# A change to a kernel

A Trainium2 kernel in raw Bass. Each change is traced through the code before it is run; then its result is given, and at the end why.

## The inputs

From the reference program:

~~~python
kernel_name = 'mk_decoder_postln_d1_seqx_r8_2929b8'
~~~

The reference program's inputs, by name, type and shape:

~~~text
x: float32 [2, 256, 128]
ctx_512: float32 [2, 512, 64]
L0_attn_Wq: float32 [128, 128]
L0_attn_bq: float32 [128]
L0_attn_Wk: float32 [8, 128]
L0_attn_Wv: float32 [8, 128]
L0_attn_bv: float32 [8]
L0_attn_Wo: float32 [128, 128]
L0_attn_bo: float32 [128]
L0_xattn_Wk: float32 [128, 128]
L0_xattn_bk: float32 [128]
L0_xattn_Wq: float32 [128, 128]
L0_xattn_bq: float32 [128]
L0_xattn_Wv: float32 [128, 128]
L0_xattn_bv: float32 [128]
L0_xattn_Wck: float32 [64, 128]
L0_xattn_bck: float32 [128]
L0_xattn_Wcq: float32 [128, 128]
L0_xattn_bcq: float32 [128]
L0_xattn_Wcv: float32 [64, 128]
L0_xattn_bcv: float32 [128]
L0_xattn_Wp: float32 [128, 128]
L0_xattn_bp: float32 [128]
L0_ffn_Wg: float32 [8, 128]
L0_ffn_W1: float32 [8, 512, 128]
L0_ffn_b1: float32 [8, 512]
L0_ffn_Wo: float32 [128, 256]
L0_ffn_bo: float32 [128]
~~~

## The kernel

This version passes the check below. Parts that the changes do not touch are left out, as marked.

~~~python
from contextlib import ExitStack
import numpy as np
import concourse.bass as bass
from concourse import mybir
F32 = mybir.dt.float32
BF16 = mybir.dt.bfloat16
U32 = mybir.dt.uint32
ALU = mybir.AluOpType
ACT = mybir.ActivationFunctionType
AX = mybir.AxisListType
P = 128
B, T, C, H, D = 2, 256, 128, 16, 8
TC, CC = 512, 64
E, HF = 8, 256
N = B * T
QT = T // P
SCALE = float(D) ** -0.5
EPS_LN = 1e-5
EPS_TOP = 1e-9
NEG = -1.0e30
HALF = 64
MROW = 48
VD = D + 1
VW = 32
TERMS = ((0, 0), (0, 1), (1, 0), (1, 1), (2, 0), (0, 2))
TERM_RUNS = (((0, 0, 2, 1), (0, 5, 1, 1), (1, 2, 2, 1), (2, 4, 1, 1)),
             ((0, 0, 3, 2), (1, 1, 2, 2), (2, 5, 1, 1)))
PAIRS = H // 2
EVICT = {"kA": "act", "qA": "act", "qB": "act", "kB": "dve", "qC": "act", "kC": "act"}
NPT = 8
CROSS_ORDER = ("BC", "CB")
NROW = 4
FIRST_W1 = 4
COSTS = {"SA": (0.43, 0.62), "SB": (0.25, 0.5), "SC": (0.22, 0.62), "MS": (0.0, 0.95), "MT": (0.15, 0.33),
# ... lines 35 to 37 left out
SHIFT = 3.4
PARTS = {"qB": 2.0, "kB": 3.0, "qC": 4.4}
LEAD = 21.96
URGENCY = {"S": (1.12, 0.8), "U": (1.05, 0.61), "PV self": 0.6, "PV cross": 0.72, "RS": 1.5, "RS kC": -0.5, "PA": 0.5, "KC": 0.9, "F": 0.09, "VC": -0.5, "GT": -3.34, "OUT": -3.34}
FIRST_SELF = 1.0
FIRST_EXPERTS = 0.5
def plan():
    groups = [(p, b, g) for b in range(B) for p in "A" for g in range(2)]
    groups += [(p, b, g) for b in range(B) for p in CROSS_ORDER[b] for g in range(2)]
    scores, shifts, probs, values = [], [], [], []
    for p, b, g in groups:
        tiles = range(QT) if p == "C" else (None,)
        scores += [("S", p, b, g, h, qt) for h in range(8) for qt in tiles] + [("MS", p, b, g)]
# ... lines 51 to 105 left out
    done, free_at, used = {}, {"pe": 0.0, "dve": 0.0, "act": 0.0}, {"w": [0.0, 0.0], "t": [0.0, 0.0], "m": [0.0], "y": [0.0]}
# ... lines 107 to 127 left out
    def urgency(s, t):
        if s[0] in ("U", "PV") and s[1:3] == ("A", 0):
            return FIRST_SELF
        if s[0] in ("S", "MS"):
            return URGENCY["S"][0 if free_at["dve"] - t < 0.8 else 1]
        if s[0] == "U":
            return URGENCY["U"][0 if free_at["act"] - t < 0.6 else 1]
        if s[0] == "RS":
            return URGENCY["RS kC" if s[1] == "kC" else "RS"]
        if s[0] == "PV":
            return URGENCY["PV self" if s[1] == "A" else "PV cross"]
        return URGENCY.get(s[0], 1.0) + (FIRST_EXPERTS if s[:2] == ("F", 0) else 0.0)
# ... lines 140 to 167 left out
        done[s] = last_of[n] = end
        out.append(s)
    return out
def build(nc, packs, out):
# ... lines 172 to 181 left out
    with ExitStack() as stack:
        def sb(name, shape, dt=F32):
            return stack.enter_context(nc.sbuf_tensor(name, shape, dt))
        def ps(name, shape):
            return stack.enter_context(nc.psum_tensor(name, shape, F32))
        def sem(name):
            return stack.enter_context(nc.semaphore(name))
        ident = sb("ident", [P, P])
        ident_bf = sb("ident_bf", [P, P], BF16)
        ident_32 = sb("ident_32", [P, 32], BF16)
        sel = sb("sel", [P, 2, 2, 3, P], BF16)
        row_ones = sb("row_ones", [P, 3])
        tri_q, tri_k = sb("tri_q", [P, P], BF16), sb("tri_k", [P, P], BF16)
        at_q, at_k = sb("at_q", [P, 2, P], BF16), sb("at_k", [P, 2, P], BF16)
# ... lines 196 to 215 left out
        q_stack = {p: sb(f"q_stack_{p}", [P, PAIRS, N], BF16) for p in "ABC"}
        k_stack_a = sb("k_stack_a", [P, N], BF16)
        k_stack_b = sb("k_stack_b", [P, PAIRS, N], BF16)
        k_stack_c = sb("k_stack_c", [P, PAIRS, B * TC], BF16)
# ... lines 220 to 222 left out
        parts_of = {k: sb(f"part_{k}", [P, 3, N], BF16) for k in ("qA", "kA", "qB", "kB", "qC")}
        left = {k: sb(f"left_{k}", [P, N]) for k in "qk"}
        part_c = sb("part_c", [P, 3, B * TC], BF16)
        val_c = sb("val_c", [P, B * TC])
        b1_stack = sb("b1_stack", [P, 2 * HF], BF16)
        NMB = len(mb_of)
        mneg = sb("mneg", [P, NMB, 3, 8])
        mpart = sb("mpart", [P, NMB, QT, 2, 3, 4], BF16)
        mrow = sb("mrow", [24, NROW, T], BF16)
        probs = sb("probs", [P, NPT, 1024])
        y_sb = sb("y_sb", [P, 8, 512])
# ... lines 234 to 241 left out
        x1 = sb("x1", [P, N // P, C])
        x2 = x1
        b1_sb = sb("b1_sb", [E, 2 * HF])
        b1_part = sb("b1_part", [E, 3, 2 * HF], BF16)
        warm, zero = sb("warm", [P, 1]), sb("zero", [P, 1])
        gate = sb("gate", [P, B, 11, QT, 8])
        gate_i = sb("gate_i", [P, B, QT, 8], U32)
        tanh_b = sb("tanh_b", [P, 4, HF])
# ... lines 250 to 257 left out
        ld_first, ld_second, ld_ctx, ld_rest, ld_row, ld_b1, ld_w1 = map(
            sem, ("ld_first", "ld_second", "ld_ctx", "ld_rest", "ld_row", "ld_b1", "ld_w1"))
        s_ident, s_ident_bf, s_sel, s_rows, s_mask, s_small, s_bsel = map(
            sem, ("ident_made", "ident_bf_made", "selectors_made", "row_ones_made", "masks_made", "small_made", "bias_sel_made"))
        cleared = {k: sem(f"cleared_{k}") for k in ("vA", "vB", "vC", "b1")}
        chain_pool, chain_dve = sem("chain_pool"), sem("chain_dve")
        s_bias, s_warm = sem("bias_scaled"), sem("warm_made")
        s_parts = {k: sem(f"parts_{k}") for k in (
            "qA0", "kA0", "qA1", "kA1", "qB0", "kB0", "qC0", "qB1", "kB1", "qC1", "kC", "b1")}
        s_b1 = sem("b1_stacked")
        s_mpart = sem("max_parts")
        s_shift = [sem(f"shift_{n}") for n in range(NMB)]
        s_pv = sem("pv_done")
# ... lines 271 to 276 left out
        def wait_full(eng, name):
            r, k = filled[name]
            eng.wait_ge(full[r], k + 1)
            return region[r]
        def emptied(ins, name):
            ins.then_inc(free[filled[name][0]], 1)
        def wait_emptied(eng, name):
            r, k = filled[name]
            eng.wait_ge(free[r], k + 1)
        def y_slot(part, b, g):
            return y_sb[:, {"A": 2 * b, "B": 4 - 4 * b, "C": 6 - 4 * b}[part] + g, :]
        def words(t):
            return t.bitcast(F32)
        def rows_of(head):
            return slice(HALF * (head % 2), HALF * (head % 2) + HALF)
        def stacked(s):
            _, name, b = s[:3]
            if name == "kA":
                return k_stack_a[:, b * T:(b + 1) * T]
            if name == "kC":
                g, j = s[3:]
                return k_stack_c[:, 4 * g + j:4 * g + j + 3:2, b * TC:(b + 1) * TC]
            dst = k_stack_b if name == "kB" else q_stack[name[1]]
            return dst[:, 4 * s[3]:4 * s[3] + 4, b * T:(b + 1) * T]
        def restacked(s, o):
            if s[1] == "kA":
                return o[:, 0:T]
            return o[:].rearrange("p (n q) -> p n q", n=2 if s[1] == "kC" else 4)
        def head_values(v):
            return v[:, 0:H * VD].rearrange("p (h w) -> p h w", w=VD)[:, :, 0:D]
        @block.tensor
        def _(pe):
            def take(r, name):
                if fills[r]:
                    pe.wait_ge(free[r], fills[r])
                filled[name] = (r, fills[r])
                fills[r] += 1
                return region[r]
            def give(ins, name):
                ins.then_inc(full[filled[name][0]], 1)
            turn = {"w": 0, "t": 0}
            def ring(kind, name):
                r = f"{kind}{turn[kind] % 2}"
                turn[kind] += 1
                return take(r, name)
            def select(o, cols, side, j, r, group, values):
                rows = slice(32 * group, 32 * group + 32)
                return nc.tensor.matmul(o[:, cols], sel[rows, side, j, r, :], values[rows, :], start=(r == 0), stop=(r == 2))
# ... lines 325 to 329 left out
            for s in steps:
                kind = s[0]
                if kind == "S":
                    _, part, b, g, h, qt = s
                    head = 8 * g + h
                    if h == 0 and not qt:
                        wait_emptied(pe, ("RS", "q" + part, b, g))
                        if part == "A":
                            wait_emptied(pe, ("RS", "kA", b))
# ... lines 339 to 341 left out
                        else:
                            for j in range(2):
                                wait_emptied(pe, ("RS", "kC", b, g, j))
                    o = ring("w", s)
                    half, pair = rows_of(head), head // 2
                    q, q0 = q_stack[part][half, pair, :], b * T
                    if part == "A":
                        for i in range(QT):
                            last = nc.tensor.matmul(o[:, i * T:(i + 1) * T], q[:, q0 + i * P:q0 + (i + 1) * P],
                                                    k_stack_a[half, q0:q0 + T], start=True, stop=True)
                    elif part == "B":
                        k = k_stack_b[half, pair, :]
                        nc.tensor.matmul(o[:, 0:P], q[:, q0:q0 + P], k[:, q0:q0 + P], start=True, stop=False)
                        for i in range(2):
                            nc.tensor.matmul(o[:, i * HALF:(i + 1) * HALF], at_q[half, i, :], tri_q[half, i * HALF:(i + 1) * HALF],
                                             start=False, stop=(i == 1))
                        nc.tensor.matmul(o[:, P:3 * P], q[:, q0 + P:q0 + T], k[:, q0:q0 + T], start=True, stop=False)
                        for i in range(2):
                            c0 = 2 * P + i * HALF
                            last = nc.tensor.matmul(o[:, c0:c0 + HALF], at_q[half, i, :], tri_q[half, i * HALF:(i + 1) * HALF],
                                                    start=False, stop=(i == 1))
                    else:
                        last = nc.tensor.matmul(o[:], q[:, q0 + qt * P:q0 + (qt + 1) * P],
                                                k_stack_c[half, pair, b * TC:(b + 1) * TC], start=True, stop=True)
# ... lines 366 to 426 left out
                elif kind == "U":
# ... lines 428 to 431 left out
                    if part == "A":
                        for kt in range(2):
                            for i in range(2):
                                c0 = i * 512 + kt * T
                                half = rows_of(i)
                                last = nc.tensor.matmul(o[:, c0:c0 + T], k_stack_a[half, q0 + kt * P:q0 + (kt + 1) * P],
                                                        q_stack[part][half, 4 * g + j, q0:q0 + T], start=True, stop=True)
                    elif part == "B":
                        pair = 4 * g + 2 * hh + j // 2
                        for i in range(2):
                            half = rows_of(i)
                            nc.tensor.matmul(o[:, i * 512:i * 512 + T], k_stack_b[half, pair, q0:q0 + P],
                                             q_stack[part][half, pair, q0:q0 + T], start=True, stop=False)
                        for n in range(2):
                            for i in range(2):
                                half = rows_of(i)
                                c0 = i * 512 + n * HALF
                                nc.tensor.matmul(o[:, c0:c0 + HALF], at_k[half, n, :], tri_k[half, n * HALF:(n + 1) * HALF],
                                                 start=False, stop=(n == 1))
                        for i in range(2):
                            half = rows_of(i)
                            c0 = i * 512 + T
                            nc.tensor.matmul(o[:, c0:c0 + P], k_stack_b[half, pair, q0 + P:q0 + T],
                                             q_stack[part][half, pair, q0 + P:q0 + T], start=True, stop=False)
                        for n in range(2):
                            for i in range(2):
                                half = rows_of(i)
                                c0 = i * 512 + T + n * HALF
                                last = nc.tensor.matmul(o[:, c0:c0 + HALF], at_k[half, n, :], tri_k[half, n * HALF:(n + 1) * HALF],
                                                        start=False, stop=(n == 1))
                    else:
                        pair = 4 * g + 2 * hh + j % 2
                        for n in range(2):
                            for i in range(2):
                                half = rows_of(i)
                                c0 = i * 512 + n * T
                                k0 = b * TC + (2 * (j // 2) + n) * P
                                last = nc.tensor.matmul(o[:, c0:c0 + T], k_stack_c[half, pair, k0:k0 + P],
                                                        q_stack[part][half, pair, q0:q0 + T], start=True, stop=True)
                    give(last, s)
                elif kind == "PV":
# ... lines 473 to 481 left out
                    for j in range(4):
# ... lines 483 to 489 left out
                        elif part == "B":
                            u = unit_of[("B", b, g, hh, j // 2 * 2)] % NPT
                            cols = slice(hh * T + kt * P, (hh + 1) * T)
                            c0 = (j % 2) * 512 + kt * T
                            v, p = v_b[:, 2 * b + kt, v_cols], probs[:, u, c0:c0 + T - kt * P]
                        else:
                            u = unit_of[("C", b, g, hh, kt // 2 * 2 + j // 2)] % NPT
                            cols = slice(hh * T, (hh + 1) * T)
                            c0 = (j % 2) * 512 + (kt % 2) * T
# ... lines 499 to 590 left out
        def _(dve):
            V = nc.vector
            linked = [0]
            def link(ins):
                linked[0] += 1
                ins.then_inc(chain_dve, 1)
                dve.wait_ge(chain_dve, linked[0])
            def split(name, b, o, scale):
                cols = slice(b * T, (b + 1) * T)
                dve.wait_ge(s_parts[f"{name}{b}"], 1)
                return V.scalar_tensor_tensor(out=left[name[0]][:, cols], in0=o, scalar=scale, in1=parts_of[name][:, 0, cols],
                                              op0=ALU.mult, op1=ALU.subtract)
            def split_low(name, b, bias):
                cols = slice(b * T, (b + 1) * T)
                done, rest_of = s_parts[f"{name}{b}"], left[name[0]][:, cols]
                V.tensor_scalar(parts_of[name][:, 1, cols], rest_of, bias, None, ALU.add).then_inc(done, 1)
                dve.wait_ge(done, 2)
                V.scalar_tensor_tensor(out=parts_of[name][:, 2, cols], in0=rest_of, scalar=bias, in1=parts_of[name][:, 1, cols],
                                       op0=ALU.add, op1=ALU.subtract).then_inc(done, 1)
            def variance(tiles):
                for i in tiles:
                    ins = V.bn_stats(stats[:, i, :], z[:, i, :])
                link(ins)
                for i in tiles:
                    ins = V.bn_aggr(mv[:, i, :], stats[:, i, :])
                ins.then_inc(s_var, 1)
            def norm(tiles, n, dst):
                dve.wait_ge(s_rstd, n + 1)
                for i in tiles:
                    ins = V.tensor_scalar(dst[:, i, :], z[:, i, :], mv[:, i, 0:1], rstd[:, n, i:i + 1],
                                          ALU.subtract, ALU.mult)
                return ins
# ... lines 623 to 644 left out
            def split_self(b):
                emptied(split("qA", b, wait_full(dve, ("qA", b))[:, 0:T], SCALE), ("qA", b))
                wait_emptied(dve, ("qA", b))
                split_low("qA", b, bias_col[:, 0:1])
                emptied(split("kA", b, wait_full(dve, ("kA", b))[:, 0:T], 1.0), ("kA", b))
                wait_emptied(dve, ("kA", b))
                split_low("kA", b, zero[:])
            split_self(0)
            n_norm = 0
            for s in steps:
                kind = s[0]
                if kind == "S":
# ... lines 657 to 660 left out
                    if part == "A":
                        dst, src = mneg[:, mb, 0:2, place], o[:].rearrange("p (a k) -> p a k", a=2)
# ... lines 663 to 668 left out
                elif kind == "MS":
                    mb = mb_of[s[1:4]]
                    wait_emptied(dve, last_s)
                    if s[1] == "B":
                        link(V.tensor_tensor(mneg[:, mb, 1, :], mneg[:, mb, 1, :], mneg[:, mb, 2, :], ALU.min))
                    rest_of = mneg[:, mb, 0:2, :].rearrange("p a (i n) -> p a i n", i=2)
# ... lines 675 to 687 left out
                elif kind == "RS" and EVICT[s[1]] == "dve":
                    o = restacked(s, wait_full(dve, s))
                    dve.wait_ge(s_rows, 1)
                    emptied(V.tensor_scalar(stacked(s), o, row_ones[:, 2:3] if s[1][0] == "k" else zero[:], None, ALU.add), s)
# ... lines 692 to 726 left out
                elif kind == "LN":
                    _, b, cross = s
                    norm(range(QT), n_norm, (x2 if cross else x1)[:, 2 * b:2 * b + 2, :]).then_inc(s_xn, 1)
# ... lines 730 to 816 left out
        def _(act):
            A = nc.scalar
# ... lines 819 to 821 left out
            def high(name, full_name, b, scale, bias):
                o = wait_full(act, full_name)
                A.activation(parts_of[name][:, 0, b * T:(b + 1) * T], o[:, 0:T], ACT.Identity, bias=bias,
                             scale=scale).then_inc(s_parts[f"{name}{b}"], 1)
            def high_self(b):
                high("qA", ("qA", b), b, SCALE, bias_col[:, 0:1])
                o = wait_full(act, ("kA", b))
                A.activation(parts_of["kA"][:, 0, b * T:(b + 1) * T], o[:, 0:T], ACT.Copy).then_inc(s_parts[f"kA{b}"], 1)
            high_self(0)
            for s in steps:
                kind = s[0]
                if kind == "U":
# ... lines 834 to 838 left out
                    if s[1] == "B":
                        ins = A.activation(dst.rearrange("p (i c) -> p i c", i=2)[:, :, 0:T + P],
                                           o[:].rearrange("p (i c) -> p i c", i=2)[:, :, 0:T + P], ACT.Exp)
# ... lines 842 to 844 left out
                elif kind == "PV" and s[4:] == (0 if s[1] == "A" else 1, last_kt[s[1]]):
                    part, b, g, hh = s[1:5]
                    act.wait_ge(s_pv, pv_of[s[1:5]] + 1)
                    emptied(A.activation(y_slot(part, b, g), region["y"][:], ACT.Copy), ("Y", part, b, g))
                elif kind == "PA":
# ... lines 850 to 854 left out
                elif kind == "RS" and EVICT[s[1]] == "act":
                    o = restacked(s, wait_full(act, s))
                    if s[1][0] == "k":
                        act.wait_ge(s_rows, 1)
                        emptied(A.activation(stacked(s), o, ACT.Identity, bias=row_ones[:, 2:3]), s)
                    else:
                        emptied(A.activation(stacked(s), o, ACT.Copy), s)
# ... lines 862 to 881 left out
        def _(pool):
            G = nc.gpsimd
            linked = [0]
            def link(ins):
                linked[0] += 1
                ins.then_inc(chain_pool, 1)
                pool.wait_ge(chain_pool, linked[0])
            def split(val, parts, done):
                link(G.tensor_tensor(val, val, parts[:, 0, :], ALU.subtract))
                G.tensor_copy(parts[:, 1, :], val).then_inc(done, 1)
                pool.wait_ge(done, 2)
                G.tensor_tensor(parts[:, 2, :], val, parts[:, 1, :], ALU.subtract).then_inc(done, 1)
            link(G.memset(ident[:], 0.0))
# ... lines 895 to 897 left out
            G.affine_select(out=ident_bf[:], in_=ident_bf[:], compare_op=ALU.not_equal, fill=1.0, base=0,
                            pattern=[[-1, P]], channel_multiplier=1).then_inc(s_ident_bf, 1)
            G.memset(v_a[:], 1.0).then_inc(cleared["vA"], 1)
            for t in (tri_q, tri_k, at_q, at_k):
                ins = G.memset(t[:], 0.0)
            link(ins)
            for i in range(2):
                half = slice(HALF * i, HALF * i + HALF)
                own, odd = [[-1, HALF]], [[1, HALF]]
                G.affine_select(out=tri_q[half, 0:HALF], in_=tri_q[half, 0:HALF], compare_op=ALU.is_ge, fill=NEG,
                                base=0, pattern=own, channel_multiplier=1)
                link(G.affine_select(out=tri_q[half, HALF:P], in_=tri_q[half, HALF:P], compare_op=ALU.is_ge, fill=NEG,
                                     base=0, pattern=own, channel_multiplier=1))
                G.affine_select(out=tri_q[half, HALF:P], in_=tri_q[half, HALF:P], compare_op=ALU.is_ge, fill=NEG,
                                base=HALF - 2, pattern=[[0, HALF]], channel_multiplier=-1)
                G.affine_select(out=tri_k[half, HALF:P], in_=tri_k[half, HALF:P], compare_op=ALU.is_ge, fill=NEG,
                                base=0, pattern=odd, channel_multiplier=-1)
                link(G.affine_select(out=tri_k[half, 0:HALF], in_=tri_k[half, 0:HALF], compare_op=ALU.is_ge, fill=NEG,
                                     base=0, pattern=odd, channel_multiplier=-1))
                G.affine_select(out=tri_k[half, 0:HALF], in_=tri_k[half, 0:HALF], compare_op=ALU.is_ge, fill=NEG,
                                base=-1, pattern=[[0, HALF]], channel_multiplier=1)
                for t, n, lo in ((at_q, 0, 0), (at_q, 1, HALF), (at_k, 0, 0), (at_k, 1, HALF)):
                    ins = G.affine_select(out=t[half, n, lo:lo + HALF], in_=t[half, n, lo:lo + HALF], compare_op=ALU.not_equal,
                                          fill=1.0, base=0, pattern=own, channel_multiplier=1)
                link(ins)
                G.affine_select(out=at_q[half, 1, HALF:P], in_=at_q[half, 1, HALF:P], compare_op=ALU.is_ge, fill=0.0,
                                base=HALF - 2, pattern=[[0, HALF]], channel_multiplier=-1)
                G.affine_select(out=at_q[half, 1, 0:HALF], in_=at_q[half, 1, 0:HALF], compare_op=ALU.is_ge, fill=1.0,
                                base=HALF - 2, pattern=[[0, HALF]], channel_multiplier=-1)
                G.affine_select(out=at_k[half, 0, 0:HALF], in_=at_k[half, 0, 0:HALF], compare_op=ALU.is_ge, fill=0.0,
                                base=-1, pattern=[[0, HALF]], channel_multiplier=1)
                ins = G.affine_select(out=at_k[half, 0, HALF:P], in_=at_k[half, 0, HALF:P], compare_op=ALU.is_ge, fill=1.0,
                                      base=-1, pattern=[[0, HALF]], channel_multiplier=1)
                link(ins)
            G.memset(half_neg[:], -0.5).then_inc(s_mask, 1)
            G.memset(v_c[:], 1.0).then_inc(cleared["vC"], 1)
            G.memset(v_b[:], 1.0).then_inc(cleared["vB"], 1)
            G.memset(words(b1_stack[:]), 0.0).then_inc(cleared["b1"], 1)
            for e in range(E):
# ... lines 937 to 939 left out
            split(val_c[:], part_c, s_parts["kC"])
# ... lines 941 to 946 left out
            G.tensor_copy(b1_part[:, 0, :], b1_sb[:]).then_inc(s_parts["b1"], 1)
            pool.wait_ge(s_parts["b1"], 1)
            split(b1_sb[:], b1_part, s_parts["b1"])
# ... lines 950 to 972 left out
        def _(sp):
# ... lines 974 to 978 left out
            sp.dma_start(b1_sb[:], packs["b1"]).then_inc(ld_b1, 16)
            stored = 0
            for s in steps:
                kind = s[0]
                if kind == "MT":
# ... lines 984 to 986 left out
                    for i in range(2):
                        row = HALF * i + MROW
                        sp.dma_start(q_stack[part][row:row + 3, 4 * g:4 * g + 4, b * T:(b + 1) * T],
                                     mrow[12 * i:12 * i + 12, mb % NROW, :]).then_inc(s_shift[mb], 16)
                    if mb == 3:
                        sp.wait_ge(cleared["b1"], 1)
                        for r in range(3):
                            sp.wait_ge(s_parts["b1"], r + 1)
                            sp.dma_start(b1_stack[E * r:E * r + E, :], b1_part[:, r, :]).then_inc(s_b1, 16)
# ... lines 996 to 1004 left out
def kernel(**inputs):
# ... lines 1006 to 1016 left out
    packs = {
        "first_0": [xT[:, 0], i["L0_attn_Wq"].T[:, order], _np.tile(i["L0_attn_Wk"].T, H), i["L0_attn_Wv"].T,
# ... lines 1019 to 1030 left out
    packs = {k: _np.ascontiguousarray(_np.concatenate(v, axis=-1)) for k, v in packs.items()}
    nc = _bacc.Bacc("TRN2", target_bir_lowering=False, num_devices=1)
    aps = {k: nc.dram_tensor(f"in_{k}", a.shape, _mybir.dt.from_np(a.dtype), kind="ExternalInput").ap()
           for k, a in packs.items()}
    out = nc.dram_tensor("out_0", (B, T, C), _mybir.dt.float32, kind="ExternalOutput").ap()
# ... lines 1036 to 1039 left out
~~~

## The check

Each version is built for the chip and then run in the instruction-level simulator with its race detector on. The run must end, and the outputs must be finite and agree with the reference within bounds. A version can fail by a data race, a semaphore race, a deadlock, NaN or inf, wrong values, a read of memory that it has not written, or a refusal by the build. The simulator fills memory that was never written with NaN and refuses most reads of bytes that still belong to an earlier tile.

## Change 1, to the kernel above

~~~diff
--- before.py
+++ after.py
@@ -46,8 +46,8 @@
     groups += [(p, b, g) for b in range(B) for p in CROSS_ORDER[b] for g in range(2)]
     scores, shifts, probs, values = [], [], [], []
     for p, b, g in groups:
-        tiles = range(QT) if p == "C" else (None,)
-        scores += [("S", p, b, g, h, qt) for h in range(8) for qt in tiles] + [("MS", p, b, g)]
+        tiles = (None,) if p == "B" else range(QT)
+        scores += [("S", p, b, g, h, qt) for h in range(4 if p == "A" else 8) for qt in tiles] + [("MS", p, b, g)]
         shifts += [("MT", p, b, g)]
         for hh in range(1 if p == "A" else 2):
             probs += [("U", p, b, g, hh, j) for j in range(0, 4, 2 if p == "B" else 1)]
@@ -191,8 +191,7 @@
         ident_32 = sb("ident_32", [P, 32], BF16)
         sel = sb("sel", [P, 2, 2, 3, P], BF16)
         row_ones = sb("row_ones", [P, 3])
-        tri_q, tri_k = sb("tri_q", [P, P], BF16), sb("tri_k", [P, P], BF16)
-        at_q, at_k = sb("at_q", [P, 2, P], BF16), sb("at_k", [P, 2, P], BF16)
+        mask_q, mask_k = sb("mask_q", [P, 2, P], BF16), sb("mask_k", [P, 2, P], BF16)
         expert_no = sb("expert_no", [P, E])
         half_neg = sb("half_neg", [P, QT])
         bias_sel = sb("bias_sel", [P, E, P], BF16)
@@ -213,14 +212,16 @@
         ctxT, wc = ctx_pack[:, 0:B * TC], ctx_pack[:, B * TC:].rearrange("p (n c) -> p n c", c=C)
         xT = sb("xT", [P, N])
         x1T = x2T = xT
-        q_stack = {p: sb(f"q_stack_{p}", [P, PAIRS, N], BF16) for p in "ABC"}
-        k_stack_a = sb("k_stack_a", [P, N], BF16)
+        q_pairs_a = sb("q_pairs_a", [P, PAIRS, N], BF16)
+        q_heads = {p: sb(f"q_heads_{p}", [P, B, PAIRS, 2, T], BF16) for p in "BC"}
+        k_stack_a = sb("k_stack_a", [P, B, 2, T], BF16)
         k_stack_b = sb("k_stack_b", [P, PAIRS, N], BF16)
         k_stack_c = sb("k_stack_c", [P, PAIRS, B * TC], BF16)
         v_a = sb("v_a", [P, N // P, VW])
         v_b = sb("v_b", [P, N // P, H * VD + VW - VD])
         v_c = sb("v_c", [P, B * TC // P, H * VD + VW - VD])
-        parts_of = {k: sb(f"part_{k}", [P, 3, N], BF16) for k in ("qA", "kA", "qB", "kB", "qC")}
+        part = {k: sb(f"part_{k}", [P, 3, N], BF16) for k in ("q", "k", "qC")}
+        parts_of = {"qA": part["q"], "kA": part["k"], "qB": part["q"], "kB": part["k"], "qC": part["qC"]}
         left = {k: sb(f"left_{k}", [P, N]) for k in "qk"}
         part_c = sb("part_c", [P, 3, B * TC], BF16)
         val_c = sb("val_c", [P, B * TC])
@@ -241,12 +242,14 @@
         rstd = sb("rstd", [P, 4 * B, QT])
         x1 = sb("x1", [P, N // P, C])
         x2 = x1
-        b1_sb = sb("b1_sb", [E, 2 * HF])
-        b1_part = sb("b1_part", [E, 3, 2 * HF], BF16)
+        b1_sb = x1[0:E].rearrange("e t c -> e (t c)")
+        b1_hi = sb("b1_hi", [E, 2 * HF], BF16)
+        b1_low = y_sb[0:E, 7, :].bitcast(BF16).rearrange("e (r n) -> e r n", r=2)
+        b1_part = [b1_hi[:], b1_low[:, 0, :], b1_low[:, 1, :]]
         warm, zero = sb("warm", [P, 1]), sb("zero", [P, 1])
         gate = sb("gate", [P, B, 11, QT, 8])
         gate_i = sb("gate_i", [P, B, QT, 8], U32)
-        tanh_b = sb("tanh_b", [P, 4, HF])
+        tanh_b = val_c[:].rearrange("p (n h) -> p n h", n=4)
         gated = sb("gated", [P, 2, HF])
         gsum = ctx_room[:, 0:4 * HF].rearrange("p (b t n) -> p b t n", b=B, t=QT)
         gT = [parts_of["qA"][:, 0:2, :].bitcast(F32), parts_of["kA"][:, 0:2, :].bitcast(F32)]
@@ -259,7 +262,7 @@
             sem, ("ld_first", "ld_second", "ld_ctx", "ld_rest", "ld_row", "ld_b1", "ld_w1"))
         s_ident, s_ident_bf, s_sel, s_rows, s_mask, s_small, s_bsel = map(
             sem, ("ident_made", "ident_bf_made", "selectors_made", "row_ones_made", "masks_made", "small_made", "bias_sel_made"))
-        cleared = {k: sem(f"cleared_{k}") for k in ("vA", "vB", "vC", "b1")}
+        cleared = {k: sem(f"cleared_{k}") for k in ("kA", "qB", "qC", "vA", "vB", "vC", "b1")}
         chain_pool, chain_dve = sem("chain_pool"), sem("chain_dve")
         s_bias, s_warm = sem("bias_scaled"), sem("warm_made")
         s_parts = {k: sem(f"parts_{k}") for k in (
@@ -292,12 +295,15 @@
         def stacked(s):
             _, name, b = s[:3]
             if name == "kA":
-                return k_stack_a[:, b * T:(b + 1) * T]
+                return [(rows_of(i), k_stack_a[rows_of(i), b, i, :]) for i in range(2)]
             if name == "kC":
                 g, j = s[3:]
-                return k_stack_c[:, 4 * g + j:4 * g + j + 3:2, b * TC:(b + 1) * TC]
-            dst = k_stack_b if name == "kB" else q_stack[name[1]]
-            return dst[:, 4 * s[3]:4 * s[3] + 4, b * T:(b + 1) * T]
+                return [(slice(0, P), k_stack_c[:, 4 * g + j:4 * g + j + 3:2, b * TC:(b + 1) * TC])]
+            pairs = slice(4 * s[3], 4 * s[3] + 4)
+            if name[0] == "q" and name != "qA":
+                return [(rows_of(i), q_heads[name[1]][rows_of(i), b, pairs, i, :]) for i in range(2)]
+            dst = k_stack_b if name == "kB" else q_pairs_a
+            return [(slice(0, P), dst[:, pairs, b * T:(b + 1) * T])]
         def restacked(s, o):
             if s[1] == "kA":
                 return o[:, 0:T]
@@ -335,34 +341,32 @@
                     if h == 0 and not qt:
                         wait_emptied(pe, ("RS", "q" + part, b, g))
                         if part == "A":
+                            pe.wait_ge(cleared["kA"], 1)
                             wait_emptied(pe, ("RS", "kA", b))
                         elif part == "B":
                             wait_emptied(pe, ("RS", "kB", b, g))
                             pe.wait_ge(s_mask, 1)
+                            pe.wait_ge(cleared["qB"], 1)
                         else:
+                            pe.wait_ge(cleared["qC"], 1)
                             for j in range(2):
                                 wait_emptied(pe, ("RS", "kC", b, g, j))
                     o = ring("w", s)
-                    half, pair = rows_of(head), head // 2
-                    q, q0 = q_stack[part][half, pair, :], b * T
+                    q0 = b * T
                     if part == "A":
-                        for i in range(QT):
-                            last = nc.tensor.matmul(o[:, i * T:(i + 1) * T], q[:, q0 + i * P:q0 + (i + 1) * P],
-                                                    k_stack_a[half, q0:q0 + T], start=True, stop=True)
-                    elif part == "B":
-                        k = k_stack_b[half, pair, :]
-                        nc.tensor.matmul(o[:, 0:P], q[:, q0:q0 + P], k[:, q0:q0 + P], start=True, stop=False)
-                        for i in range(2):
-                            nc.tensor.matmul(o[:, i * HALF:(i + 1) * HALF], at_q[half, i, :], tri_q[half, i * HALF:(i + 1) * HALF],
-                                             start=False, stop=(i == 1))
-                        nc.tensor.matmul(o[:, P:3 * P], q[:, q0 + P:q0 + T], k[:, q0:q0 + T], start=True, stop=False)
-                        for i in range(2):
-                            c0 = 2 * P + i * HALF
-                            last = nc.tensor.matmul(o[:, c0:c0 + HALF], at_q[half, i, :], tri_q[half, i * HALF:(i + 1) * HALF],
-                                                    start=False, stop=(i == 1))
+                        last = nc.tensor.matmul(o[:], q_pairs_a[:, 4 * g + h, q0 + qt * P:q0 + (qt + 1) * P],
+                                                k_stack_a[:, b, :, :].rearrange("p i k -> p (i k)"), start=True, stop=True)
                     else:
-                        last = nc.tensor.matmul(o[:], q[:, q0 + qt * P:q0 + (qt + 1) * P],
-                                                k_stack_c[half, pair, b * TC:(b + 1) * TC], start=True, stop=True)
+                        q, pair = q_heads[part][:, b, head // 2, head % 2, :], head // 2
+                    if part == "B":
+                        k = k_stack_b[:, pair, q0:q0 + T]
+                        nc.tensor.matmul(o[:, 0:T], q[:, P:T], k, start=True, stop=False)
+                        nc.tensor.matmul(o[:, T:T + P], q[:, 0:P], k[:, 0:P], start=False, stop=False)
+                        last = nc.tensor.matmul(o[:, P:3 * P], ident_bf[:], mask_q[:].rearrange("p n k -> p (n k)"),
+                                                start=False, stop=True)
+                    elif part == "C":
+                        last = nc.tensor.matmul(o[:], q[:, qt * P:(qt + 1) * P],
+                                                k_stack_c[:, pair, b * TC:(b + 1) * TC], start=True, stop=True)
                     give(last, s)
                 elif kind == "PA":
                     b = s[1]
@@ -430,44 +434,29 @@
                     o = ring("t", s)
                     q0 = b * T
                     if part == "A":
-                        for kt in range(2):
-                            for i in range(2):
+                        for i in range(2):
+                            for kt in range(2):
                                 c0 = i * 512 + kt * T
-                                half = rows_of(i)
-                                last = nc.tensor.matmul(o[:, c0:c0 + T], k_stack_a[half, q0 + kt * P:q0 + (kt + 1) * P],
-                                                        q_stack[part][half, 4 * g + j, q0:q0 + T], start=True, stop=True)
+                                last = nc.tensor.matmul(o[:, c0:c0 + T], k_stack_a[:, b, i, kt * P:(kt + 1) * P],
+                                                        q_pairs_a[:, 4 * g + j, q0:q0 + T], start=True, stop=True)
                     elif part == "B":
                         pair = 4 * g + 2 * hh + j // 2
-                        for i in range(2):
-                            half = rows_of(i)
-                            nc.tensor.matmul(o[:, i * 512:i * 512 + T], k_stack_b[half, pair, q0:q0 + P],
-                                             q_stack[part][half, pair, q0:q0 + T], start=True, stop=False)
-                        for n in range(2):
-                            for i in range(2):
-                                half = rows_of(i)
-                                c0 = i * 512 + n * HALF
-                                nc.tensor.matmul(o[:, c0:c0 + HALF], at_k[half, n, :], tri_k[half, n * HALF:(n + 1) * HALF],
-                                                 start=False, stop=(n == 1))
-                        for i in range(2):
-                            half = rows_of(i)
-                            c0 = i * 512 + T
-                            nc.tensor.matmul(o[:, c0:c0 + P], k_stack_b[half, pair, q0 + P:q0 + T],
-                                             q_stack[part][half, pair, q0 + P:q0 + T], start=True, stop=False)
-                        for n in range(2):
-                            for i in range(2):
-                                half = rows_of(i)
-                                c0 = i * 512 + T + n * HALF
-                                last = nc.tensor.matmul(o[:, c0:c0 + HALF], at_k[half, n, :], tri_k[half, n * HALF:(n + 1) * HALF],
-                                                        start=False, stop=(n == 1))
+                        near = o[:, 0:512].rearrange("p (i q) -> p i q", i=2)
+                        q = q_heads[part][:, b, pair, :, :]
+                        nc.tensor.matmul(o[:, 0:512], k_stack_b[:, pair, q0:q0 + P], q.rearrange("p i q -> p (i q)"),
+                                         start=True, stop=False)
+                        nc.tensor.matmul(o[:, 512:512 + T].rearrange("p (i q) -> p i q", i=2),
+                                         k_stack_b[:, pair, q0 + P:q0 + T], q[:, :, P:T], start=True, stop=False)
+                        nc.tensor.matmul(near[:, :, 0:P], ident_bf[:], mask_k[:], start=False, stop=True)
+                        last = nc.tensor.matmul(o[:, 512:512 + T], ident_bf[:], mask_k[:].rearrange("p n q -> p (n q)"),
+                                                start=False, stop=True)
                     else:
                         pair = 4 * g + 2 * hh + j % 2
                         for n in range(2):
-                            for i in range(2):
-                                half = rows_of(i)
-                                c0 = i * 512 + n * T
-                                k0 = b * TC + (2 * (j // 2) + n) * P
-                                last = nc.tensor.matmul(o[:, c0:c0 + T], k_stack_c[half, pair, k0:k0 + P],
-                                                        q_stack[part][half, pair, q0:q0 + T], start=True, stop=True)
+                            k0 = b * TC + (2 * (j // 2) + n) * P
+                            last = nc.tensor.matmul(o[:, n * 512:(n + 1) * 512], k_stack_c[:, pair, k0:k0 + P],
+                                                    q_heads[part][:, b, pair, :, :].rearrange("p i q -> p (i q)"),
+                                                    start=True, stop=True)
                     give(last, s)
                 elif kind == "PV":
                     _, part, b, g, hh, kt = s
@@ -490,12 +479,12 @@
                         elif part == "B":
                             u = unit_of[("B", b, g, hh, j // 2 * 2)] % NPT
                             cols = slice(hh * T + kt * P, (hh + 1) * T)
-                            c0 = (j % 2) * 512 + kt * T
+                            c0 = 512 * kt + (j % 2) * (T - kt * P)
                             v, p = v_b[:, 2 * b + kt, v_cols], probs[:, u, c0:c0 + T - kt * P]
                         else:
                             u = unit_of[("C", b, g, hh, kt // 2 * 2 + j // 2)] % NPT
                             cols = slice(hh * T, (hh + 1) * T)
-                            c0 = (j % 2) * 512 + (kt % 2) * T
+                            c0 = (kt % 2) * 512 + (j % 2) * T
                             v, p = v_c[:, 4 * b + kt, v_cols], probs[:, u, c0:c0 + T]
                         last = nc.tensor.matmul(y_open[32 * j:32 * j + VW, cols], v, p, start=(kt == 0),
                                                 stop=(kt == last_kt[part]), tile_position=(0, 32 * j))
@@ -659,7 +648,7 @@
                     place = 4 * (h % 2) + h // 2
                     o = wait_full(dve, s)
                     if part == "A":
-                        dst, src = mneg[:, mb, 0:2, place], o[:].rearrange("p (a k) -> p a k", a=2)
+                        dst, src = mneg[:, mb, qt, h:h + 5:4], o[:].rearrange("p (i k) -> p i k", i=2)
                     elif part == "B":
                         dst, src = mneg[:, mb, :, place], o[:, 0:3 * P].rearrange("p (a k) -> p a k", a=3)
                     else:
@@ -670,8 +659,8 @@
                     mb = mb_of[s[1:4]]
                     wait_emptied(dve, last_s)
                     if s[1] == "B":
-                        link(V.tensor_tensor(mneg[:, mb, 1, :], mneg[:, mb, 1, :], mneg[:, mb, 2, :], ALU.min))
-                    rest_of = mneg[:, mb, 0:2, :].rearrange("p a (i n) -> p a i n", i=2)
+                        link(V.tensor_tensor(mneg[:, mb, 1, :], mneg[:, mb, 0, :], mneg[:, mb, 1, :], ALU.min))
+                    rest_of = (mneg[:, mb, 2:0:-1, :] if s[1] == "B" else mneg[:, mb, 0:2, :]).rearrange("p a (i n) -> p a i n", i=2)
                     link(V.tensor_copy(mpart[:, mb, :, :, 0, :], rest_of))
                     link(V.tensor_tensor(rest_of, rest_of, mpart[:, mb, :, :, 0, :], ALU.subtract))
                     link(V.tensor_copy(mpart[:, mb, :, :, 1, :], rest_of))
@@ -688,7 +677,9 @@
                 elif kind == "RS" and EVICT[s[1]] == "dve":
                     o = restacked(s, wait_full(dve, s))
                     dve.wait_ge(s_rows, 1)
-                    emptied(V.tensor_scalar(stacked(s), o, row_ones[:, 2:3] if s[1][0] == "k" else zero[:], None, ALU.add), s)
+                    for rows, dst in stacked(s):
+                        ins = V.tensor_scalar(dst, o[rows], row_ones[rows, 2:3] if s[1][0] == "k" else zero[rows], None, ALU.add)
+                    emptied(ins, s)
                 elif kind == "MT":
                     mb = mb_of[s[1:4]]
                     if mb >= NROW:
@@ -837,8 +828,7 @@
                     o = wait_full(act, s)
                     dst = probs[:, n % NPT, :]
                     if s[1] == "B":
-                        ins = A.activation(dst.rearrange("p (i c) -> p i c", i=2)[:, :, 0:T + P],
-                                           o[:].rearrange("p (i c) -> p i c", i=2)[:, :, 0:T + P], ACT.Exp)
+                        ins = A.activation(dst[:, 0:3 * T], o[:, 0:3 * T], ACT.Exp)
                     else:
                         ins = A.activation(dst, o[:], ACT.Exp)
                     emptied(ins, s)
@@ -856,9 +846,14 @@
                     o = restacked(s, wait_full(act, s))
                     if s[1][0] == "k":
                         act.wait_ge(s_rows, 1)
-                        emptied(A.activation(stacked(s), o, ACT.Identity, bias=row_ones[:, 2:3]), s)
-                    else:
-                        emptied(A.activation(stacked(s), o, ACT.Copy), s)
+                    if s[1] in ("kA", "qB", "qC"):
+                        act.wait_ge(cleared[s[1]], 1)
+                    for rows, dst in stacked(s):
+                        if s[1][0] == "k":
+                            ins = A.activation(dst, o[rows], ACT.Identity, bias=row_ones[rows, 2:3])
+                        else:
+                            ins = A.activation(dst, o[rows], ACT.Copy)
+                    emptied(ins, s)
                 elif kind == "PROJ":
                     b = s[1]
                     high("qB", ("qB", b), b, SCALE, bias_col[:, 1:2])
@@ -887,10 +882,10 @@
                 ins.then_inc(chain_pool, 1)
                 pool.wait_ge(chain_pool, linked[0])
             def split(val, parts, done):
-                link(G.tensor_tensor(val, val, parts[:, 0, :], ALU.subtract))
-                G.tensor_copy(parts[:, 1, :], val).then_inc(done, 1)
+                link(G.tensor_tensor(val, val, parts[0], ALU.subtract))
+                G.tensor_copy(parts[1], val).then_inc(done, 1)
                 pool.wait_ge(done, 2)
-                G.tensor_tensor(parts[:, 2, :], val, parts[:, 1, :], ALU.subtract).then_inc(done, 1)
+                G.tensor_tensor(parts[2], val, parts[1], ALU.subtract).then_inc(done, 1)
             link(G.memset(ident[:], 0.0))
             G.affine_select(out=ident[:], in_=ident[:], compare_op=ALU.not_equal, fill=1.0, base=0,
                             pattern=[[-1, P]], channel_multiplier=1).then_inc(s_ident, 1)
@@ -898,38 +893,19 @@
             G.affine_select(out=ident_bf[:], in_=ident_bf[:], compare_op=ALU.not_equal, fill=1.0, base=0,
                             pattern=[[-1, P]], channel_multiplier=1).then_inc(s_ident_bf, 1)
             G.memset(v_a[:], 1.0).then_inc(cleared["vA"], 1)
-            for t in (tri_q, tri_k, at_q, at_k):
+            G.memset(words(k_stack_a[:].rearrange("p b i k -> p (b i k)")), 0.0).then_inc(cleared["kA"], 1)
+            for t in (mask_q, mask_k):
                 ins = G.memset(t[:], 0.0)
             link(ins)
-            for i in range(2):
-                half = slice(HALF * i, HALF * i + HALF)
-                own, odd = [[-1, HALF]], [[1, HALF]]
-                G.affine_select(out=tri_q[half, 0:HALF], in_=tri_q[half, 0:HALF], compare_op=ALU.is_ge, fill=NEG,
-                                base=0, pattern=own, channel_multiplier=1)
-                link(G.affine_select(out=tri_q[half, HALF:P], in_=tri_q[half, HALF:P], compare_op=ALU.is_ge, fill=NEG,
-                                     base=0, pattern=own, channel_multiplier=1))
-                G.affine_select(out=tri_q[half, HALF:P], in_=tri_q[half, HALF:P], compare_op=ALU.is_ge, fill=NEG,
-                                base=HALF - 2, pattern=[[0, HALF]], channel_multiplier=-1)
-                G.affine_select(out=tri_k[half, HALF:P], in_=tri_k[half, HALF:P], compare_op=ALU.is_ge, fill=NEG,
-                                base=0, pattern=odd, channel_multiplier=-1)
-                link(G.affine_select(out=tri_k[half, 0:HALF], in_=tri_k[half, 0:HALF], compare_op=ALU.is_ge, fill=NEG,
-                                     base=0, pattern=odd, channel_multiplier=-1))
-                G.affine_select(out=tri_k[half, 0:HALF], in_=tri_k[half, 0:HALF], compare_op=ALU.is_ge, fill=NEG,
-                                base=-1, pattern=[[0, HALF]], channel_multiplier=1)
-                for t, n, lo in ((at_q, 0, 0), (at_q, 1, HALF), (at_k, 0, 0), (at_k, 1, HALF)):
-                    ins = G.affine_select(out=t[half, n, lo:lo + HALF], in_=t[half, n, lo:lo + HALF], compare_op=ALU.not_equal,
-                                          fill=1.0, base=0, pattern=own, channel_multiplier=1)
-                link(ins)
-                G.affine_select(out=at_q[half, 1, HALF:P], in_=at_q[half, 1, HALF:P], compare_op=ALU.is_ge, fill=0.0,
-                                base=HALF - 2, pattern=[[0, HALF]], channel_multiplier=-1)
-                G.affine_select(out=at_q[half, 1, 0:HALF], in_=at_q[half, 1, 0:HALF], compare_op=ALU.is_ge, fill=1.0,
-                                base=HALF - 2, pattern=[[0, HALF]], channel_multiplier=-1)
-                G.affine_select(out=at_k[half, 0, 0:HALF], in_=at_k[half, 0, 0:HALF], compare_op=ALU.is_ge, fill=0.0,
-                                base=-1, pattern=[[0, HALF]], channel_multiplier=1)
-                ins = G.affine_select(out=at_k[half, 0, HALF:P], in_=at_k[half, 0, HALF:P], compare_op=ALU.is_ge, fill=1.0,
-                                      base=-1, pattern=[[0, HALF]], channel_multiplier=1)
-                link(ins)
+            for n in range(2):
+                G.affine_select(out=mask_q[:, n, :], in_=mask_q[:, n, :], compare_op=ALU.is_ge, fill=NEG, base=0,
+                                pattern=[[-1, P]], channel_multiplier=1)
+                G.affine_select(out=mask_k[:, n, :], in_=mask_k[:, n, :], compare_op=ALU.is_ge, fill=NEG, base=0,
+                                pattern=[[1, P]], channel_multiplier=-1)
             G.memset(half_neg[:], -0.5).then_inc(s_mask, 1)
+            pool.wait_ge(s_parts["kA0"], 3)
+            for p in "BC":
+                G.memset(words(q_heads[p][:].rearrange("p b n i q -> p (b n i q)")), 0.0).then_inc(cleared["q" + p], 1)
             G.memset(v_c[:], 1.0).then_inc(cleared["vC"], 1)
             G.memset(v_b[:], 1.0).then_inc(cleared["vB"], 1)
             G.memset(words(b1_stack[:]), 0.0).then_inc(cleared["b1"], 1)
@@ -937,16 +913,16 @@
                 ins = G.memset(expert_no[:, e:e + 1], float(e))
             ins.then_inc(s_small, 1)
             wait_emptied(pool, ("KC",))
-            split(val_c[:], part_c, s_parts["kC"])
+            split(val_c[:], [part_c[:, r, :] for r in range(3)], s_parts["kC"])
             pool.wait_ge(ld_row, 16)
             pool.wait_ge(ld_rest, 16)
             for i in range(N // P):
                 ins = G.tensor_tensor(xpb[:, i, :], x_sb[:, i, :], bias_row[:, 3, :], ALU.add)
             ins.then_inc(s_xres, 1)
             pool.wait_ge(ld_b1, 16)
-            G.tensor_copy(b1_part[:, 0, :], b1_sb[:]).then_inc(s_parts["b1"], 1)
+            G.tensor_copy(b1_part[0], b1_sb).then_inc(s_parts["b1"], 1)
             pool.wait_ge(s_parts["b1"], 1)
-            split(b1_sb[:], b1_part, s_parts["b1"])
+            split(b1_sb, b1_part, s_parts["b1"])
             link(G.memset(words(bias_sel[:].rearrange("p e n -> p (e n)")), 0.0))
             for r in range(3):
                 ins = G.affine_select(out=bias_sel[0:3 * E], in_=bias_sel[0:3 * E], compare_op=ALU.not_equal, fill=1.0,
@@ -976,7 +952,7 @@
             sp.dma_start(ctx_pack, packs["ctx"]).then_inc(ld_ctx, 16)
             sp.dma_start(bias_row[:].rearrange("p n c -> p (n c)"), packs["rows"].partition_broadcast(P)).then_inc(ld_row, 16)
             sp.dma_start(rest[:], packs["rest"]).then_inc(ld_rest, 16)
-            sp.dma_start(b1_sb[:], packs["b1"]).then_inc(ld_b1, 16)
+            sp.dma_start(b1_sb, packs["b1"]).then_inc(ld_b1, 16)
             stored = 0
             for s in steps:
                 kind = s[0]
@@ -986,13 +962,17 @@
                     wait_emptied(sp, s)
                     for i in range(2):
                         row = HALF * i + MROW
-                        sp.dma_start(q_stack[part][row:row + 3, 4 * g:4 * g + 4, b * T:(b + 1) * T],
-                                     mrow[12 * i:12 * i + 12, mb % NROW, :]).then_inc(s_shift[mb], 16)
+                        pairs = slice(4 * g, 4 * g + 4)
+                        if part == "A":
+                            dst = q_pairs_a[row:row + 3, pairs, b * T:(b + 1) * T]
+                        else:
+                            dst = q_heads[part][row:row + 3, b, pairs, i, :]
+                        sp.dma_start(dst, mrow[12 * i:12 * i + 12, mb % NROW, :]).then_inc(s_shift[mb], 16)
                     if mb == 3:
                         sp.wait_ge(cleared["b1"], 1)
                         for r in range(3):
                             sp.wait_ge(s_parts["b1"], r + 1)
-                            sp.dma_start(b1_stack[E * r:E * r + E, :], b1_part[:, r, :]).then_inc(s_b1, 16)
+                            sp.dma_start(b1_stack[E * r:E * r + E, :], b1_part[r]).then_inc(s_b1, 16)
                     if 0 <= mb - FIRST_W1 < E // 2:
                         for e in (2 * (mb - FIRST_W1), 2 * (mb - FIRST_W1) + 1):
                             sp.dma_start(w1T[:, e, :], packs["w1T"][:, e * 2 * HF:(e + 1) * 2 * HF]).then_inc(ld_w1, 16)
~~~

### Trace

1. The hunks in order.
- `plan`: A scores become 4 pairs × 2 query tiles; B and C counts stay.
- `mask_q`, `mask_k` `[P, 2, P]` replace `tri_*`, `at_*`.
- `q_stack` becomes `q_pairs_a` and `q_heads` (B, C); `k_stack_a` becomes `[P, B, 2, T]`; qA/qB and kA/kB share parts.
- `b1_sb` lies in `x1`, `b1_low` in `y_sb` slot 7, `tanh_b` in `val_c`.
- `cleared` gains kA, qB, qC; `stacked` returns a list.
- PE S, U and PV: full 128-row contraction, new columns.
- DVE: A reduction target, B row order, RS loop. ACT: Exp over 768 columns, RS waits and loop.
- Pool: new memsets, mask selects, wait on `s_parts["kA0"]`, split arguments. SP: b1 and shift destinations.

2. S for A. Is every element of `mneg` still written? h runs 0..3 and qt 0..1, one `[P, 512]` product each. Even-head scores are columns 0:256 and odd-head scores 256:512. `mneg[:, mb, qt, h:h+5:4]` gives places 0,4 at h=0; 1,5 at h=1; 3,7 at h=3. The former rule `4 * (h % 2) + h // 2` puts head pair h at h and h+4, the same places. Eight places × two tiles are covered.

3. A full contraction needs zeros in the other half. `k_stack_a` is memset and signals `cleared["kA"]`. ACT waits for it before RS kA writes rows 0:64 of i=0 and rows 64:128 of i=1, and PE waits before the first S. The ones of `row_ones` are added only in the written half, so the other head's shift rows 48:51 or 112:115 meet zeros in U. `q_pairs_a` is fully written by RS. This holds.

4. `q_heads`: each is 2·8·2·256 = 8192 bf16, and `words` makes 4096 words. ACT waits on `cleared["qB"]` or `["qC"]` before evicting, and PE before S. The shift DMA follows MS, which follows S, hence the clear. Its destination `[3, 4, 256]` holds 3072 elements, as does the `[12, 256]` source. The zeroed half is not NaN.

5. Does `pool.wait_ge(s_parts["kA0"], 3)` deadlock? ACT adds one in `high_self(0)`, DVE adds two in `split_low("kA", 0, ...)`. Both stand before the step loops. The printed lines there wait for the projections, while `ident_bf`, `v_a`, `cleared["kA"]` and `s_mask` are issued earlier on Pool. No printed line ties kA0 to the later memsets.

6. B scores in PSUM. `o[:, 0:256]` is query tile 1 against all keys, with start=True clearing the bank's bits. `o[:, 256:384]` has start=False with cleared bits, so the Trainium skill's PSUM page makes it an overwrite. The identity product then adds to columns 128:384: query 1/key 1 and query 0/key 0. Both diagonal blocks get `mask_q`, which keeps p − k ≥ 0. Correct.

7. B maxima. Slots are 0 = q1k0, 1 = q1k1, 2 = q0k0. The min of 0 and 1 lands in 1, and `2:0:-1` yields slots 2, 1, meaning query tiles 0, 1. The negative step is within the row and the free dimension. The order is right.

8. U and PV for B. Bank 0 holds key tile 0 for heads i=0,1 at 0 and 256; bank 1 holds key tile 1, query tile 1, at 512 and 640. `mask_k` is added at 0:128, 256:384 and 512:768, keeping q − k ≥ 0. Exp covers exactly 0:768. PV at kt=0 reads (j%2)·256, width 256; at kt=1 it reads 512 + (j%2)·128, width 128. No unwritten column of 768:1024 is read.

9. U and PV for C. Output is n·512 + i·256, and PV reads `(kt % 2) * 512 + (j % 2) * T`. U index kt//2·2 + j//2 selects pair j//2 and key pair kt//2. These match. A keeps i·512 + kt·256; a second start in a bank clears bits, not data, and nothing accumulates afterwards.

10. Masks. Each select acts in place on a memset joined by `link(ins)`. The selects have no link of their own, but the next Pool instruction, `half_neg`, carries `s_mask`. Is that increment late enough? The passing code closed four memsets by the increment of the last, so the same-engine completion order is already accepted by the check; every select writes its own region and no Pool instruction reads it.

11. Shared parts. ACT `high("qB", ...)` for b=0 rewrites the columns PE read in RS qA. It waits for the qB projection's full count, given by PE after self attention and after RS qA in PE order, and the matrix page states matmuls complete in program order. For `gT`, the GT step of b=0 must follow RS qB of b=1. The order comes from `plan`, partly left out; GT's urgency −3.34 against RS 1.5 points to the safe order.

12. `tanh_b` over `val_c`. Pool's last read of `val_c` brings `s_parts["kC"]` to 3. PE RS kC needs the parts, and C attention of b=0 precedes its experts. The chain closes it.

13. `b1_sb` in `x1`. Could DVE's LN overwrite it while Pool splits? `norm` waits on `s_rstd`. Its producer is left out; `half_neg` of shape `[P, QT]`, made on Pool, fits a power taken there after the split. If so, LN follows the split. The deciding lines are not printed.

14. `b1_low` in `y_sb` slot 7. `y_slot("C", 0, 1)` = 6 + 1 = 7 is its only attention writer; slots 0..6 are the others. Pool writes it early; SP reads it by DMA after mb=3 and signals `s_b1`. C01 is mb=5, so ACT's write follows `s_shift[5]`, issued later on SP. The DMA page says a later DMA's completion says nothing about an earlier one's on engines that the later one does not use. No printed ACT line waits on `s_b1`, so the order rests on queue behaviour or hidden waits; the distance is two whole groups.

15. Operands and space. The changed compute slices start at partitions 0 or 64; Pool touches no PSUM; N is at most 512 per matmul within one bank. Growth is 16 + 1 KiB for stacks, less 6 (parts), 4 (b1), 4 (tanh) and 0.5 (masks): about 2.5 KiB. The total cannot be formed.

16. Weighing. Layout, masks and clears agree arithmetically. The riskiest new access is the ACT write of slot 7 against the DMA read of `b1_low`, ordered in print only through the later shift DMAs on the same SP queue (`s_shift[5]`); next is `x1` against Pool's split, closed only if `s_rstd` comes from Pool. No certain fault was found. The forecast is a pass, with a data race as the main alternative.

Verdict before the run: it passes the check (chance of passing: 66 in 100).

### Result

The version failed with a data race.

~~~text
RaceCondition: Single-core race (core 0)
WRITE(y_sb) without proper synchronization with prior op READ(y_sb) that updates b1_stacked to 32, but this WRITE only waited on b1_stacked >= 0. The prior op is SDMA packets on HWDGE queue of SP (qSPDynamicHW) engines 0,1,2,3,4,5,6,7 (#15 on engine 0).
Prior Instruction I-3186 :  SP DMACopy wait:S[parts_b1]>=2 out=[dt.bfloat16@b1_stack_set+4096:[[512, 8], [1, 512]]] in=[dt.bfloat16@y_sb_set+7168:[[8192, 8], [1, 512]]] queue=qSPDynamicHW mode=Copy oob_is_err=True cce_op=AluOpType.bypass single_packet=False ant_dge_precooked=False  update:S[b1_stacked]+=16
Current Instruction I-2857 : ACT Activation wait:S[pv_done]>=12 out=[dt.float32@y_sb_set+3584:[[4096, 128], [1, 512]]] in=[dt.float32@y_set:[[512, 128], [1, 512]], 0, 1, 0] func=ActivationFunctionType.Copy  update:S[free_y]++1
~~~

## Trying a fix

Step 14 found it: the prior DMA reads `y_sb` from bf16 element 7168, fp32 element 3584, slot 7, which I-2857 writes for C, b=0, g=1. ACT waited on `pv_done` 12, never on `b1_stacked`. ACT needs all three increments of 16, hence 48.

~~~diff
--- before.py
+++ after.py
@@ -836,4 +836,6 @@
                     part, b, g, hh = s[1:5]
                     act.wait_ge(s_pv, pv_of[s[1:5]] + 1)
+                    if (part, b, g) == ("C", 0, 1):
+                        act.wait_ge(s_b1, 48)
                     emptied(A.activation(y_slot(part, b, g), region["y"][:], ACT.Copy), ("Y", part, b, g))
                 elif kind == "PA":
~~~

The count 48 needs every packet of the three DMAs, including the one for `r` = 2, so both reads of `b1_low` precede the write. SP issues them at `mb == 3`, likely before the shifts that C01 needs, and their waits lead only to Pool's loads and splits, so a deadlock is unlikely. The remaining risk is a later race hidden so far, above all `gT` over the shared parts or `tanh_b` over `val_c`, whose orders rest on left-out lines. Chance of passing: 83 in 100.

The patched version passed the check.

The run confirms the missing wait on `s_b1`; it was not run on a chip. The patch cures the fault and gives up only letting the C01 eviction run ahead of the b1 copies. "their waits lead only to Pool's loads and splits" is false: Pool also waits on `s_parts["kA0"]` and `("KC",)`. No race was reported on `gT` or `tanh_b`.

## Why change 1 failed

The DMA page gives the deciding rule: the copy's own completion semaphore orders a later access; a later copy's completion covers an earlier copy's read only on the same queue and engine. The b1 copy uses engines 0 to 7; the shift copies, with slowest dims 3 and 12, use 0 to 2. On a chip a late copy could read attention outputs as bias, improbable four groups later. Before, `b1_part` was its own tensor.

The trace in hindsight. Step 14 found the pair and wrote "No printed ACT line waits on `s_b1`", then excused it by "queue behaviour or hidden waits"; step 16 called it ordered "in print" by `s_shift[5]`, though no wait on `s_shift` is printed. Completion of a shift copy was left to stand in for that of the b1 copy, against the page that step 14 itself cited.

Its count is wrong too. `groups` gives four A entries, then B and C of b=0, so in that order C01 is index 7, four after 3, not "mb=5" or two. The wait on `pv_done` agrees: 4 + 4 + 4.

Step 13 inferred a Pool producer of `s_rstd` from the shape of `half_neg`, without a line. The printed lines still do not settle it, but the patched version adds no wait there and passed, so the check reported no race on `x1`.

Step 10 leaned on the passing code for select completion; the patched version keeps the same selects and the same `s_mask` increment, so that step stood.

To carry over. When a scratch tensor is folded into a buffer that a DMA still reads, find for the buffer's next writer a wait that carries that DMA's own completion; a later DMA's semaphore on the same queue covers at most the engines both use.
